# A change to a kernel

A Trainium2 kernel in Tile for eight cores. Each change is traced through the code before it is run; then its result is given, and at the end why.

## The inputs

From the reference program:

~~~python
kernel_name = 'mk_xattn_seq_d2_seqx_r4_65af5c'
~~~

The reference program's inputs, by name, type and shape, before any split over the cores:

~~~text
x: bfloat16 [4, 1024, 256]
ctx_1024: bfloat16 [4, 154, 256]
L0_xattn_Wq1: bfloat16 [256, 256]
L0_xattn_Wkv1: bfloat16 [256, 512]
L0_xattn_Wo1: bfloat16 [256, 256]
L0_xattn_bo1: bfloat16 [256]
L0_xattn_Wq2: bfloat16 [256, 256]
L0_xattn_Wkv2: bfloat16 [256, 512]
L0_xattn_Wo2: bfloat16 [256, 256]
L0_xattn_bo2: bfloat16 [256]
L0_xattn_Wff1: bfloat16 [256, 2048]
L0_xattn_bff1: bfloat16 [2048]
L0_xattn_Wff2: bfloat16 [1024, 256]
L0_xattn_bff2: bfloat16 [256]
L0_xattn_ln1_s: bfloat16 [256]
L0_xattn_ln1_b: bfloat16 [256]
L0_xattn_ln2_s: bfloat16 [256]
L0_xattn_ln2_b: bfloat16 [256]
L0_xattn_ln3_s: bfloat16 [256]
L0_xattn_ln3_b: bfloat16 [256]
L1_xattn_Wq: bfloat16 [256, 256]
L1_xattn_bq: bfloat16 [256]
L1_xattn_Wk: bfloat16 [256, 256]
L1_xattn_bk: bfloat16 [256]
L1_xattn_Wv: bfloat16 [256, 256]
L1_xattn_bv: bfloat16 [256]
~~~

## The kernel

This version passes the check below. Parts that the changes do not touch are left out, as marked.

~~~python
from collections import deque
from concourse import mybir, bass
F32 = mybir.dt.float32
BF = mybir.dt.bfloat16
I32 = mybir.dt.int32
U32 = mybir.dt.uint32
AF = mybir.ActivationFunctionType
ALU = mybir.AluOpType
AX = mybir.AxisListType
ET = mybir.EngineType
EPS = 1e-5
NK = 154
LIMIT = 60.0
def input_shard_spec():
    return {
        "x": (("core_a", "core_b"), None, None),
        "ctx_1024": (("core_a", "core_b"), None, None),
    }
class Item:
    def __init__(self, scores, act, after, pe=0.26, cost=0.905, after_pe=None, after_dve=0.0):
        self.scores, self.act, self.after = scores, act, after
        self.pe, self.cost, self.after_pe, self.after_dve = pe, cost, after_pe, after_dve
        self.stream = None
class Flow:
    SEM, SWITCH = 0.1, 0.11
    def __init__(self):
        self.pe = self.act = self.dve = 0.0
        self.streams, self.extra = [], deque()
        self.slots = deque([0.0, 0.0], maxlen=2)
        self.banks = deque([0.0, 0.0], maxlen=2)
        self.mode = None
        self.made = set()
        self.immediate = self.last = False
    def add(self, gen, rank=1, delay=0.0):
        s = [gen, self.pe + delay, rank]
        self.streams.append(s)
        return s
    def use_pe(self, dt, after, mode):
        start = max(self.pe, after) + (self.SWITCH if mode != self.mode else 0.0)
        self.mode = mode
        self.pe = start + dt
        return self.pe + self.SEM
    def step(self, s):
        try:
            y = next(s[0])
        except StopIteration:
            self.streams.remove(s)
            return
        if isinstance(y, list):
            self.extra.extend(y)
            y[-1].stream = s
            s[1] = float("inf")
            return
        pe, act, dve, lat = y
        t = s[1]
        if pe:
            t = self.use_pe(pe, max(t, self.banks[0]), "m")
        if act:
            self.act = max(self.act, t) + act
            t = self.act + self.SEM
        if dve:
            self.dve = max(self.dve, t) + dve
            t = self.dve + self.SEM
        if pe:
            self.banks.append(t)
        s[1] = t + lat if lat or s[2] else self.pe
    def need(self, stream, *what):
        while not self.made.issuperset(what):
            self.step(stream)
    def issue(self, it):
        it.scores()
        t = self.use_pe(it.pe, self.slots[0], "s")
        it.act()
        self.act = max(self.act, t) + it.cost
        end = self.act + self.SEM
        if it.after_pe is None:
            it.after()
            if it.after_dve:
                self.dve = max(self.dve, end) + it.after_dve
                end = self.dve + self.SEM
            self.slots.append(end)
        else:
            self.slots.append(end)
            self.pending.append((end, it))
        if it.stream is not None:
            it.stream[1] = end
    def run(self, items=()):
        items, self.pending = deque(items), deque()
        while items or self.extra or self.pending or self.streams:
            if not items and not self.pending and not self.last:
                self.last = True
                self.tail()
            now = self.pe + 0.02
            choice = []
            if items or self.extra:
                q = self.extra if self.extra else items
                choice.append((self.slots[0], 0, lambda: self.issue(q.popleft())))
            if self.pending:
                choice.append((self.pending[0][0], 1, self.finish))
            for s in self.streams:
                if s[1] < float("inf"):
                    choice.append((s[1], 2 + s[2], lambda s=s: self.step(s)))
            ready = [c for c in choice if c[0] <= now]
            if ready:
                min(ready, key=lambda c: (c[1], c[0]))[2]()
                continue
            t = min(c[0] for c in choice)
            self.pe = max(self.pe, t)
    def finish(self):
        end, it = self.pending.popleft()
        if it.after():
            t = self.use_pe(it.after_pe, end, "v")
            if it.after_dve:
                self.dve = max(self.dve, t) + it.after_dve
    def request(self, *its):
        if self.immediate:
            for it in its:
                it.scores()
                it.act()
                it.after()
        else:
            yield list(its)
def kernel(tc, ins, outs):
    nc = tc.nc
    pid = nc.sync.partition_id()
    half = pid % 2
    W = lambda n: ins["L0_xattn_" + n]
    L = lambda n: ins["L1_xattn_" + n]
    flow = Flow()
    lead = []
    with (
        tc.sbuf_pool(name="const", bufs=1) as cp,
        tc.sbuf_pool(name="work", bufs=1) as wk,
        tc.sbuf_pool(name="pbuf", bufs=7) as pp,
        tc.psum_pool(name="spool", bufs=2) as sp,
        tc.psum_pool(name="upool", bufs=2) as up,
        tc.psum_pool(name="mpool", bufs=2) as mp,
    ):
        mm = nc.tensor.matmul
# ... lines 140 to 142 left out
        def ps(dt=F32):
            n = 512 if dt == F32 else 1024
            if wide[0]:
                turn[0] += 1
                if turn[0] % 2:
                    return up.tile([128, n], dt, name="mu", tag="u")
            return mp.tile([128, n], dt, name="m", tag="m")
        xv = ins["x"][0]
        x_all = cp.tile([128, 8, 256], BF, name="x_all")
# ... lines 152 to 156 left out
        def colvec(name, ap, eng):
            t = cp.tile([128, 2], BF, name=name)
            eng.dma_start(out=t[:], in_=ap.rearrange("(k p) -> p k", p=128))
            return t
        def wload(name, ap, kt, n, eng):
            t = cp.tile([128, kt, n], BF, name=name)
            eng.dma_start(out=t[:], in_=ap.rearrange("(k p) n -> p k n", p=128))
            return t
        def bcast(name, ap):
            t = cp.tile([128, 256], BF, name=name)
            nc.sync.dma_start(out=t[:], in_=ap.rearrange("(o n) -> o n", o=1).broadcast_to([128, 256]))
            return t
# ... lines 169 to 172 left out
        ctx = cp.tile([128, 2, 256], BF, name="ctx")
# ... lines 174 to 179 left out
        wqL = cp.tile([128, 2, 257], BF, name="wqL")
# ... lines 181 to 185 left out
        ident = cp.tile([128, 128], BF, name="ident")
        ones = cp.tile([128, 256], BF, name="ones")
        epsc = cp.tile([128, 1], F32, name="epsc")
        mhalf = cp.tile([128, 2], F32, name="mhalf")
        va = [cp.tile([128, 2, 16, 32], BF, name=f"va{i}") for i in range(4)]
        wk1p = cp.tile([128, 2, 16, 32], BF, name="wk1p")
        wq1p = cp.tile([128, 2, 16, 32], BF, name="wq1p")
        wk2p = cp.tile([128, 2, 16, 32], BF, name="wk2p")
        wq2p = cp.tile([128, 2, 16, 32], BF, name="wq2p")
        wo1 = cp.tile([128, 4, 256], BF, name="wo1")
        wo2 = cp.tile([128, 4, 256], BF, name="wo2")
        bff1 = cp.tile([128, 2048], BF, name="bff1")
        def pad(dst, w, eng):
            eng.tensor_copy(dst[:, :, :, 0:16], w.rearrange("p k (h i) -> p k h i", i=16))
        zT = [cp.tile([128, 2, 256], BF, name=f"zT{i}") for i in range(4)]
        z1 = {}
        mv1 = cp.tile([128, 8, 2], F32, name="mv1")
        kq0 = [cp.tile([128, 2, 256], BF, name=f"kq0{g}") for g in range(4)]
        kTt = [[cp.tile([128, 2, 256], BF, name=f"kT{i}{gg}") for gg in range(2)] for i in range(1, 4)]
        q1t = [cp.tile([128, 2, 256], BF, name=f"q1{gg}") for gg in range(2)]
        qp = [cp.tile([128, 2, 4, 256], BF, name=f"qp{c}") for c in range(2)]
        def pad_q(c, gs):
            for j in range(4):
                r = slice(32 * j, 32 * j + 32)
                if c == 0:
                    for g in gs:
                        nc.vector.tensor_copy(qp[c][r, j % 2, g, :], kq0[g][r, 1, :])
                else:
                    nc.vector.tensor_copy(qp[c][r, j % 2, gs[0] : gs[-1] + 1, :], q1t[gs[0] // 2][r, :, :])
        def kT(i, g):
            return kq0[g][:, 0, :] if i == 0 else kTt[i - 1][g // 2][:, g % 2, :]
        def qT(c, g):
            return kq0[g][:, 1, :] if c == 0 else q1t[g // 2][:, g % 2, :]
        def ln1_stats(i):
            for t in range(2 * i, 2 * i + 2):
                st = wk.tile([128, 6], F32, name="st", tag="st", bufs=4)
                nc.vector.bn_stats(st[:], x_all[:, t, :])
                nc.vector.bn_aggr(mv1[:, t, :], st[:])
        def rstd_pow(var, n, tag):
            rs = wk.tile([128, n], F32, name="rs" + tag, tag="rs" + tag, bufs=2)
            ve = wk.tile([128, n], F32, name="ve" + tag, tag="ve" + tag, bufs=2)
            nc.vector.tensor_scalar(ve[:], var, EPS, None, op0=ALU.add)
            nc.gpsimd.tensor_tensor(rs[:], ve[:], mhalf[:, 0:n], op=ALU.pow)
            return rs
        def ln1_apply(i, eng, rs):
            z1[i] = wk.tile([128, 2, 256], BF, name="z1", tag="z1", bufs=2)
            for j in range(2):
                t = 2 * i + j
                eng.tensor_scalar(z1[i][:, j, :], x_all[:, t, :], mv1[:, t, 0:1], rs[:, j : j + 1], op0=ALU.subtract, op1=ALU.mult)
        def ln1_transpose(i, act=False):
            pt = ps(BF)[:, 0:512].rearrange("p (k n) -> p k n", k=2)
            for j in range(2):
                for k in range(2):
                    tp(pt[:, k, j * 128 : (j + 1) * 128], z1[i][:, j, k * 128 : (k + 1) * 128], ident[:])
            for k in range(2):
                if act and k:
                    nc.scalar.activation(zT[i][:, k, :], pt[:, k, :], AF.Identity, scale=s1f[:, k : k + 1], bias=b1f[:, k : k + 1])
                else:
                    nc.vector.tensor_scalar(zT[i][:, k, :], pt[:, k, :], s1[:, k : k + 1], b1[:, k : k + 1], op0=ALU.mult, op1=ALU.add)
        def proj(dst, parts):
            pk = ps().rearrange("p (a n) -> p a n", a=2)
            for a, (w, g, i) in enumerate(parts):
                for k in range(2):
                    mm(pk[:, a, :], lhsT=w[:, k, 4 * g : 4 * g + 4, :], rhs=zT[i][:, k, :], start=k == 0, stop=k == 1)
            return pk
        def proj_kq0(g):
            pk = proj(None, [(wk1p, g, 0), (wq1p, g, 0)])
            nc.vector.tensor_copy(kq0[g][:], pk)
            pad_q(0, [g])
            flow.made.add(("k", 0, g // 2, g))
        def proj_k(i, gg):
            pk = proj(None, [(wk1p, 2 * gg, i), (wk1p, 2 * gg + 1, i)])
            nc.vector.tensor_copy(kTt[i - 1][gg][:], pk)
            flow.made.add(("k", i, gg))
        def proj_q1(gg):
            pk = proj(None, [(wq1p, 2 * gg, 1), (wq1p, 2 * gg + 1, 1)])
            nc.vector.tensor_copy(q1t[gg][:], pk)
            pad_q(1, [2 * gg, 2 * gg + 1])
            flow.made.add(("q1", gg))
        def proj_v(i):
            pv = ps().rearrange("p (j n) -> p j n", j=2)
            for j in range(2):
                for k in range(2):
                    mm(pv[:, j, :], lhsT=zT[i][:, k, j * 128 : (j + 1) * 128], rhs=wkv1[:, k, 256:512], start=k == 0, stop=k == 1)
            nc.vector.tensor_copy(va[i][:, :, :, 0:16], pv.rearrange("p j (h d) -> p j h d", d=16))
            flow.made.add(("v", i))
        def attn1_items(n, kp_major, ub, done, shift=None):
            c, qs = n // 2, slice(n % 2 * 128, n % 2 * 128 + 128)
            order = [(g, kp) for kp in range(4) for g in range(4)] if kp_major else [(g, kp) for g in range(4) for kp in range(4)]
            utile, left = {}, {g: 4 for g in range(4)}
            span = 4 if kp_major else 2
            todo = []
            def values():
                for g, kp, pt in todo:
                    flow.need(lead[0], ("v", kp))
                    b, a = divmod(g, span)
                    if b not in utile:
                        utile[b] = up.tile([128, 512], F32, name="u", tag="u")
                    u = utile[b][:, 128 * a : 128 * a + 128]
                    for kk in range(2):
                        for j in range(4):
                            mm(
                                u[32 * j : 32 * j + 32, :],
                                lhsT=va[kp][:, kk, 4 * g + j, :],
                                rhs=pt[:, j // 2, j % 2, kk, :],
                                start=left[g] == 4 and kk == 0 and a == 0,
                                stop=left[g] == 1 and kk == 1,
                                skip_group_check=True,
                            )
                    left[g] -= 1
                for g in dict.fromkeys(g for g, _, _ in todo):
                    if g % span == span - 1 and left[g] == 0:
                        gs = list(range(g + 1 - span, g + 1))
                        nc.vector.tensor_copy(ub[:, gs[0] : g + 1, :], utile[g // span][:, 0 : 128 * span].rearrange("p (a n) -> p a n", a=span))
                        done(gs)
                todo.clear()
            def make(g, kp):
                box = {}
                def scores():
                    flow.need(lead[0], ("k", 0, g // 2, g) if kp == 0 else ("k", kp, g // 2))
                    if c == 1:
                        flow.need(lead[0], ("q1", g // 2))
                    st = sp.tile([128, 2, 2, 2, 128], F32, name="s", tag="s")
                    box["s"] = st
                    for kk in range(2):
                        for j in (0, 2, 1, 3):
                            r = slice(64 * (j // 2), 64 * (j // 2) + 64)
                            o = st[:, j // 2, j % 2, kk, :]
                            mm(o, lhsT=kT(kp, g)[r, kk * 128 : (kk + 1) * 128], rhs=qp[c][r, j % 2, g, qs], start=True, stop=shift is None)
                            if shift is not None:
                                mm(o, lhsT=shift[0][:, 4 * g + j, :], rhs=shift[1][:], start=False, stop=True)
                def act():
                    p = pp.tile([128, 2, 2, 2, 128], BF, name="p", tag="p")
                    nc.scalar.activation(p[:], box["s"][:], AF.Exp, scale=0.125)
                    box["p"] = p
                def after():
                    todo.append((g, kp, box["p"]))
                    if len(todo) < 2:
                        return False
                    values()
                    return True
                return Item(scores, act, after, after_pe=0.26, after_dve=0.35 if kp == 3 and g % span == span - 1 else 0.0)
            return [make(g, kp) for g, kp in order]
        cT = cp.tile([128, 2, 160], BF, name="cT")
        cTr = cp.tile([128, 2, 4, 32], BF, name="cTr")
        k2T = cp.tile([128, 4, 160], BF, name="k2T")
        k2r = cp.tile([128, 16, 32], BF, name="k2r")
        k2a = cp.tile([128, 2, 4, 128], BF, name="k2a")
        v2a = cp.tile([128, 16, 32], BF, name="v2a")
        v2r = cp.tile([128, 4, 128], BF, name="v2r")
        tailmask = cp.tile([128, 32], BF, name="tailmask")
        mrow = cp.tile([128, 4, 32], BF, name="mrow")
        m1T = cp.tile([128, 2, 257], BF, name="m1T")
        aL = cp.tile([128, 2, 160], BF, name="aL")
        c0 = cp.tile([128, 160], BF, name="c0")
        vL = cp.tile([128, 2, 256], BF, name="vL")
        wvLT = cp.tile([128, 2, 256], BF, name="wvLT")
        xb1 = cp.tile([128, 4, 256], F32, name="xb1")
        spread = cp.tile([16, 512], BF, name="spread")
        selh = cp.tile([128, 32], BF, name="selh")
        p3s = [cp.tile([128, 160], BF, name=f"p3{t}") for t in range(2)]
        box = {}
        def idle(n):
            d = ps()
            for _ in range(n):
                mm(d[:, 0:256], lhsT=ones[:, 0:128], rhs=ones[:], start=True, stop=True)
        def tail():
            wide[0] = True
            for s in flow.streams:
                if 1 <= s[2] < 1.5:
                    s[2] = 2.3 - s[2]
            flow.banks = deque([0.0] * 4, maxlen=4)
        flow.idle, flow.tail = idle, tail
        def pool_fills():
            g = nc.gpsimd
            g.memset(wk2p[:, :, :, 16:32], 0.0)
            pad(wk2p, wkv2[:, :, 0:256], g)
            g.memset(qp[1][:].bitcast(U32), 0)
            g.memset(k2r[:].bitcast(U32), 0)
            g.memset(k2a[:].bitcast(U32), 0)
            g.memset(v2a[:, :, 16:32], 1.0)
            g.memset(v2r[:], 0.0)
            g.memset(mrow[:], 0.0)
            g.memset(mrow[0:1, :, 0:26], 1.0)
            g.memset(c0[:], 0.0)
        def pool_late():
            g = nc.gpsimd
            for t in range(4):
                g.tensor_tensor(xb1[:, t, :], x_all[:, t, :], bo1[:], op=ALU.add)
            g.memset(spread[:], 1.0)
            g.affine_select(out=spread[:], in_=spread[:], pattern=[[1, 512]], compare_op=ALU.is_ge, fill=0.0, base=0, channel_multiplier=-32)
            g.affine_select(out=spread[:], in_=spread[:], pattern=[[-1, 512]], compare_op=ALU.is_ge, fill=0.0, base=31, channel_multiplier=32)
            g.memset(wq2p[:, :, :, 16:32], 0.0)
            pad(wq2p, wq2[:], g)
            g.memset(selh[:], 1.0)
            g.affine_select(out=selh[:], in_=selh[:], pattern=[[-32, 32]], compare_op=ALU.is_ge, fill=0.0, base=0, channel_multiplier=1)
            g.affine_select(out=selh[:], in_=selh[:], pattern=[[32, 32]], compare_op=ALU.is_ge, fill=0.0, base=31, channel_multiplier=-1)
            for v in ("s2", "b2", "s3", "b3"):
                f = cp.tile([128, 2], F32, name=v + "f")
                g.tensor_copy(f[:], box[v][:])
                box[v] = f
            for t in range(2):
                g.memset(p3s[t][:, NK:160], 0.0)
        def late_loads():
            for t, ap in ((wo1, W("Wo1")), (wo2, W("Wo2"))):
                nc.gpsimd.memset(t[:].bitcast(U32), 0)
                v = ap.rearrange("(g j i) n -> j i g n", j=4, i=16)
                for j in range(4):
                    nc.sync.dma_start(out=t[32 * j : 32 * j + 16, :, :], in_=v[j])
                if t is wo1:
                    box["s2"], box["b2"] = colvec("s2", W("ln2_s"), nc.sync), colvec("b2", W("ln2_b"), nc.sync)
            box["s3"], box["b3"] = colvec("s3", W("ln3_s"), nc.sync), colvec("b3", W("ln3_b"), nc.sync)
            box["bo2"] = bcast("bo2", W("bo2"))
            box["bff2"] = bcast("bff2", W("bff2"))
            box["wff1"] = wload("wff1", W("Wff1"), 2, 2048, nc.sync)
            box["wff2"] = wload("wff2", W("Wff2"), 8, 256, nc.sync)
            nc.gpsimd.memset(bff1[:].bitcast(U32), 0)
            nc.sync.dma_start(out=bff1[0:1, :], in_=W("bff1").rearrange("(o n) -> o n", o=1))
        def ctx_side():
            pt = ps(BF)[:, 0:320].rearrange("p (k n) -> p k n", k=2)
            for k in range(2):
# ... lines 407 to 471 left out
        mxk = cp.tile([128, 4], F32, name="mxk")
        mxq = cp.tile([128, 2], F32, name="mxq")
        mx2 = cp.tile([128, 8], F32, name="mx2")
        def norm_max(dst, srcs, n):
            sqs = []
            for ap in srcs:
                m = ap.shape[1]
                sq = wk.tile([128, m, n], BF, name="sq", tag=f"sq{m}_{n}", bufs=5 - m if m < 4 else 2)
                (nc.vector if flow.last else nc.gpsimd).tensor_tensor(sq[:], ap, ap, op=ALU.mult)
                sqs += [sq[:, a, :] for a in range(m)]
            yield 0, 0, 0.35 if flow.last else 0, 0.1 if flow.last else 2.6
            pm = ps()[:, 0:n]
            for g in range(4):
                mm(pm[32 * g : 32 * g + 32, :], lhsT=selh[:], rhs=sqs[g], start=True, stop=True)
            nc.vector.tensor_reduce(dst, pm, axis=AX.X, op=ALU.max)
            yield 0.25, 0, 0.3, 0
        def until(what):
            while what not in flow.made:
                yield 0, 0, 0, 0.5
        def guard1():
            yield from until("ctx2")
            for i in range(4):
                srcs = [kq0[g][:, 0:1, :] for g in range(4)] if i == 0 else [kTt[i - 1][gg][:] for gg in range(2)]
                yield from norm_max(mxk[:, i : i + 1], srcs, 256)
            yield from norm_max(mxq[:, 0:1], [kq0[g][:, 1:2, :] for g in range(4)], 256)
            yield from norm_max(mxq[:, 1:2], [q1t[gg][:] for gg in range(2)], 256)
            yield from norm_max(mx2[:, 0:1], [k2T[:]], 160)
        flag = cp.tile([1, 2], I32, name="flag")
        bounds = [0]
        def counted(gen):
            yield from gen
            bounds[0] += 1
            if bounds[0] == 5:
                yield from verdict()
        def verdict():
            t = wk.tile([128, 8], F32, name="vd", tag="vd")
            nc.vector.tensor_reduce(t[:, 0:1], mxk[:], axis=AX.X, op=ALU.max)
            nc.vector.tensor_reduce(t[:, 1:2], mxq[:], axis=AX.X, op=ALU.max)
            nc.vector.tensor_reduce(t[:, 2:3], mx2[:, 1:5], axis=AX.X, op=ALU.max)
            nc.vector.tensor_tensor(t[:, 3:4], t[:, 0:1], t[:, 1:2], op=ALU.mult)
            nc.vector.tensor_tensor(t[:, 4:5], mx2[:, 0:1], t[:, 2:3], op=ALU.mult)
            ok = wk.tile([128, 2], BF, name="vok", tag="vok")
            nc.vector.tensor_scalar(ok[:], t[:, 3:5], (8.0 * LIMIT) ** 2, None, op0=ALU.is_le)
            pm = ps()
            mm(pm[0:1, 0:2], lhsT=ones[:, 0:1], rhs=ok[:], start=True, stop=True)
            nok = wk.tile([1, 2], F32, name="nok", tag="nok")
            nc.vector.tensor_copy(nok[:], pm[0:1, 0:2])
            nc.vector.tensor_scalar(flag[:, 0:1], nok[:, 0:1], nok[:, 1:2], None, op0=ALU.add)
            yield 0.1, 0, 0.2, 0
        def evac(dst, src, dt, scale=None, bias=None):
            if flow.last and flow.act + dt < flow.dve + dt:
                if scale is None:
                    nc.scalar.copy(dst, src)
                else:
                    nc.scalar.activation(dst, src, AF.Identity, scale=scale, bias=bias)
                return dt, 0
            if scale is None:
                nc.vector.tensor_copy(dst, src)
            else:
                nc.vector.tensor_scalar(dst, src, scale, bias, op0=ALU.mult, op1=ALU.add)
            return 0, dt
        o_all = cp.tile([128, 4, 256], BF, name="o_all")
        every = cp.tile([128, 8, 4, 256], BF, name="every")
        def normalize(us, aT, n):
            G, T = us.shape[1], n // 128
            sm = ps()
            for t in range(T):
                for g in range(G):
                    c = 4 * (t * G + g)
                    mm(sm[:, c : c + 4], lhsT=us[:, g, t * 128 : (t + 1) * 128], rhs=ident[:, 16:128:32], start=True, stop=True)
            rc = wk.tile([128, T, 4 * G], BF, name="rc", tag=f"rc{G}{T}", bufs=3)
            with nc.allow_low_precision(reason="softmax normalizer in bf16"):
                nc.vector.reciprocal(rc[:], sm[:, 0 : 4 * T * G].rearrange("p (t h) -> p t h", t=T))
            yield 0.08, 0, 0.17, 0
            pr = ps(BF)
            for t in range(T):
                tp(pr[0 : 4 * G, t * 128 : (t + 1) * 128], rc[:, t, :], ident[:])
            rT = wk.tile([4 * G, n], BF, name="rT", tag=f"rT{G}{n}", bufs=3)
            a, d = evac(rT[:], pr[0 : 4 * G, 0:n], 0.2)
            yield 0.1, a, d, 0
            rb = ps()
            for g in range(G):
                mm(rb[:, g * n : (g + 1) * n], lhsT=spread[0 : 4 * G, g * 128 : (g + 1) * 128], rhs=rT[:], start=True, stop=True)
            nc.vector.tensor_tensor(aT, us, rb[:, 0 : G * n].rearrange("p (g n) -> p g n", g=G), op=ALU.mult)
            yield 0.07 * G, 0, 0.15 * G, 0
        def layer_norm_T(xr, s, b, zzT, sfx):
            mv = wk.tile([128, 2], F32, name="mv", tag="mv" + sfx, bufs=2)
            st = wk.tile([128, 6], F32, name="st", tag="st", bufs=4)
            nc.vector.bn_stats(st[:], xr[:])
            nc.vector.bn_aggr(mv[:], st[:])
            rs = rstd_pow(mv[:, 1:2], 1, "l" + sfx)
            yield 0.53, 0, 0.85, 0.75
            zz = wk.tile([128, 256], BF, name="zz", tag="zz" + sfx, bufs=2)
            nc.vector.tensor_scalar(zz[:], xr[:], mv[:, 0:1], rs[:], op0=ALU.subtract, op1=ALU.mult)
            yield 0, 0, 0.33, 0
            pt = ps(BF)
            for k in range(2):
                tp(pt[:, k * 128 : (k + 1) * 128], zz[:, k * 128 : (k + 1) * 128], ident[:])
            ad = [evac(zzT[:, k, :], pt[:, k * 128 : (k + 1) * 128], 0.26, s[:, k : k + 1], b[:, k : k + 1]) for k in range(2)]
            yield 0.15, ad[0][0] + ad[1][0], ad[0][1] + ad[1][1], 0
        def out_proj(aT, wo, res, xr):
            po = ps()[:, 0:256]
            for g in range(4):
                mm(po, lhsT=aT[:, g, :], rhs=wo[:, g, :], start=g == 0, stop=g == 3)
            nc.vector.tensor_tensor(xr[:], po, res, op=ALU.add)
        def post(n, aT, sel=None):
            c, t = n // 2, n % 2
            sfx = str(t)
            x1 = wk.tile([128, 256], F32, name="x1", tag="x1" + sfx)
            out_proj(aT[:], wo1, xb1[:, 2 * c + t, :], x1)
            zzT = wk.tile([128, 2, 128], BF, name="zzT", tag="zzT" + sfx, bufs=2)
            yield from layer_norm_T(x1, box["s2"], box["b2"], zzT, sfx)
            x1b = wk.tile([128, 256], F32, name="x1b", tag="x1b" + sfx)
            nc.gpsimd.tensor_tensor(x1b[:], x1[:], box["bo2"][:], op=ALU.add)
            q2 = wk.tile([128, 4, 128], BF, name="q2", tag="q2" + sfx, bufs=2)
            pq = ps().rearrange("p (g n) -> p g n", g=4)
            for g in range(4):
                for k in range(2):
                    mm(pq[:, g, :], lhsT=wq2p[:, k, 4 * g : 4 * g + 4, :], rhs=zzT[:, k, :], start=k == 0, stop=k == 1)
            a, d = evac(q2[:], pq, 0.55)
            yield 0.53, a, d, 0
            mT = None
            yield from until("ctx2")
            if sel is None:
                flow.add(counted(norm_max(mx2[:, 1 + n : 2 + n], [q2[:]], 128)), rank=3)
            else:
                m2 = wk.tile([128, 16], BF, name="m2", tag="m2")
                for h in range(16):
                    r = slice(32 * (h % 4), 32 * (h % 4) + 32)
                    sx = ps()[:, 0:NK]
                    mm(sx, lhsT=q2[r, h // 4, :], rhs=k2T[r, h // 4, 0:NK], start=True, stop=True)
                    nc.vector.tensor_reduce(m2[:, h : h + 1], sx, axis=AX.X, op=ALU.max, negate=True)
                pt = ps(BF)[0:16, 0:128]
                tp(pt, m2[:], ident[:])
                mT = wk.tile([16, 128], BF, name="mT2", tag="mT2")
                nc.vector.tensor_copy(mT[:], pt)
            last = mT is None
            pr = wk.tile([128, 4, 128], BF, name="pr", tag="pr" + sfx)
            sr = ps().rearrange("p (g n) -> p g n", g=4)
            for g in range(4):
                mm(sr[:, g, :], lhsT=k2r[:, 4 * g : 4 * g + 4, :], rhs=q2[:, g, :], start=True, stop=last)
                if not last:
                    mm(sr[:, g, :], lhsT=spread[:, g * 128 : (g + 1) * 128], rhs=mT[:], start=False, stop=True)
            nc.scalar.activation(pr[:], sr, AF.Exp, scale=0.125)
            yield 0.27, 0.48, 0, 0
            p2 = []
            def make(gg):
                bx = {}
                def scores():
                    s = sp.tile([128, 2, 4, 128], F32, name="s", tag="s")
                    bx["s"] = s
                    for a in range(2):
                        g = 2 * gg + a
                        for j in (0, 2, 1, 3):
                            r = slice(64 * (j // 2), 64 * (j // 2) + 64)
                            mm(s[:, j // 2, 2 * a + j % 2, :], lhsT=k2a[r, j % 2, g, :], rhs=q2[r, g, :], start=True, stop=last)
                            if not last:
                                mm(s[:, j // 2, 2 * a + j % 2, :], lhsT=sel[:, 4 * g + j, :], rhs=mT[:], start=False, stop=True)
                def act():
                    p = pp.tile([128, 2, 4, 128], BF, name="p", tag="p")
                    nc.scalar.activation(p[:], bx["s"][:], AF.Exp, scale=0.125)
                    p2.append(p)
                return Item(scores, act, lambda: None)
            yield from flow.request(make(0), make(1))
            us = wk.tile([128, 4, 128], BF, name="us2", tag="us2" + sfx, bufs=2)
            u = ps().rearrange("p (g n) -> p g n", g=4)
            for g in range(4):
                mm(u[:, g, :], lhsT=v2r[:, g, :], rhs=pr[:, g, :], start=g == 0, stop=True, skip_group_check=True)
            for g in range(4):
                for j in range(4):
                    mm(u[32 * j : 32 * j + 32, g, :], lhsT=v2a[:, 4 * g + j, :], rhs=p2[g // 2][:, j // 2, 2 * (g % 2) + j % 2, :], start=False, stop=True, skip_group_check=True)
            a, d = evac(us[:], u, 0.55)
            yield 0.55, a, d, 0
            aT2 = wk.tile([128, 4, 128], BF, name="aT2", tag="aT2" + sfx)
            yield from normalize(us[:], aT2[:], 128)
            x2 = wk.tile([128, 256], F32, name="x2", tag="x2" + sfx)
            out_proj(aT2[:], wo2, x1b[:], x2)
            zzT = wk.tile([128, 2, 128], BF, name="zzT", tag="zzT" + sfx, bufs=2)
            yield from layer_norm_T(x2, box["s3"], box["b3"], zzT, sfx)
            x2b = wk.tile([128, 256], F32, name="x2b", tag="x2b" + sfx)
            nc.gpsimd.tensor_tensor(x2b[:], x2[:], box["bff2"][:], op=ALU.add)
            hT = wk.tile([128, 8, 128], BF, name="hT", tag="hT" + sfx, bufs=2)
            def make_ff(fp):
                bx = {}
                def scores():
                    pf = sp.tile([128, 2, 4, 128], F32, name="s", tag="s")
                    bx["s"] = pf
                    for w, off in ((0, 1024), (1, 0)):
                        for i in range(2):
                            col = off + (2 * fp + i) * 128
                            mm(pf[:, w, i, :], lhsT=bff1[:, col : col + 128], rhs=ones[:, 0:128], start=True, stop=False)
                            for k in range(2):
                                mm(pf[:, w, i, :], lhsT=box["wff1"][:, k, col : col + 128], rhs=zzT[:, k, :], start=False, stop=k == 1)
                def act():
                    th = wk.tile([128, 2, 128], BF, name="th", tag="th" + sfx, bufs=2)
                    nc.scalar.activation(th[:], bx["s"][:, 0, 0:2, :], AF.Tanh, scale=0.851)
                    bx["th"] = th
                def after():
                    a = wk.tile([128, 2, 128], BF, name="ga", tag="ga" + sfx, bufs=2)
                    nc.vector.scalar_tensor_tensor(a[:], bx["th"][:], 1.0, bx["s"][:, 0, 0:2, :], op0=ALU.add, op1=ALU.mult)
                    nc.vector.tensor_tensor(hT[:, 2 * fp : 2 * fp + 2, :], a[:], bx["s"][:, 1, 0:2, :], op=ALU.mult)
                return Item(scores, act, after, pe=0.8, cost=0.265, after_dve=0.68)
            for fp in range(4):
                yield from flow.request(make_ff(fp))
            x3b = wk.tile([128, 256], BF, name="x3b", tag="x3b" + sfx)
            pf = ps()[:, 0:256]
            for f in range(8):
                mm(pf, lhsT=hT[:, f, :], rhs=box["wff2"][:, f, :], start=f == 0, stop=f == 7)
            nc.vector.scalar_tensor_tensor(x3b[:], pf, 0.5, x2b[:], op0=ALU.mult, op1=ALU.add)
            yield 1.05, 0, 0.34, 0
            pt = ps(BF)[:, 0:256]
            for k in range(2):
                tp(pt[:, k * 128 : (k + 1) * 128], x3b[:, k * 128 : (k + 1) * 128], ident[:])
            x3T = wk.tile([128, 256], BF, name="x3T", tag="x3T" + sfx)
            a, d = evac(x3T[:], pt, 0.3)
            yield 0.15, a, d, 0
            yield from until("ctx")
            s = ps()[:, 0:NK]
            mm(s, lhsT=ones[:, 0:128], rhs=c0[:, 0:NK], start=True, stop=False)
            for k in range(2):
                mm(s, lhsT=x3T[:, k * 128 : (k + 1) * 128], rhs=aL[:, k, 0:NK], start=False, stop=k == 1)
            nm = wk.tile([128, 1], F32, name="nm", tag="nm" + sfx)
            nc.vector.tensor_reduce(nm[:], s, axis=AX.X, op=ALU.max, negate=True)
            p3 = p3s[t]
            sm = wk.tile([128, 1], F32, name="sm", tag="sm" + sfx)
            nc.scalar.activation(p3[:, 0:NK], s, AF.Exp, bias=nm[:], accum_out=sm[:])
            ri = wk.tile([128, 1], F32, name="ri", tag="ri" + sfx)
            nc.vector.reciprocal(ri[:], sm[:])
            yield 0.25, 0.4, 0.35, 0.2
            pt2 = ps(BF)
            tp(pt2[:, 0:128], p3[:, 0:128], ident[:])
            tp(pt2[0:32, 128:256], p3[:, 128:160], ident[:])
            p3T = wk.tile([128, 256], BF, name="p3T", tag="p3T" + sfx)
            evac(p3T[:, 0:128], pt2[:, 0:128], 0.15)
            a, d = evac(p3T[0:32, 128:256], pt2[0:32, 128:256], 0.15)
            yield 0.15, 2 * a, 2 * d, 0
            pf2 = ps()[:, 0:256]
            mm(pf2, lhsT=p3T[:, 0:128], rhs=vL[:, 0, :], start=True, stop=False)
            mm(pf2, lhsT=p3T[0:32, 128:256], rhs=vL[0:32, 1, :], start=False, stop=True)
            nc.vector.scalar_tensor_tensor(o_all[:, 2 * c + t, :], pf2, ri[:], x3b[:], op0=ALU.mult, op1=ALU.add)
            yield 0.27, 0, 0.34, 0
        ub = [cp.tile([128, 4, 128], BF, name=f"ub{n}") for n in range(4)]
        aT = [cp.tile([128, 4, 128], BF, name=f"aT{n}") for n in range(4)]
        s1f = cp.tile([128, 2], F32, name="s1f")
        b1f = cp.tile([128, 2], F32, name="b1f")
        def finish_groups(n):
            count = [0]
            def after(gs):
                us, dst = ub[n][:, gs[0] : gs[-1] + 1, :], aT[n][:, gs[0] : gs[-1] + 1, :]
                def run():
                    yield 0, 0, 0, 0.9
                    yield from until("late")
                    yield from normalize(us, dst, 128)
                    count[0] += len(gs)
                    if count[0] == 4:
                        flow.add(post(n, aT[n]), rank=1.3 - 0.1 * n if flow.last else 1 + 0.1 * n)
                flow.add(run(), rank=1)
            return after
        rs = {}
        def first():
            def stats(i):
                ln1_stats(i)
                rs[i] = rstd_pow(mv1[:, 2 * i : 2 * i + 2, 1], 2, f"p{i}")
# ... lines 735 to 773 left out
        with tc.manual_schedule(engines={ET.PE, ET.Activation, ET.DVE, ET.Pool}):
# ... lines 775 to 792 left out
            sd = wk.tile([128, 2], F32, name="sd", tag="sd")
            nc.scalar.activation(sd[:], mv1[:, 0:2, 1], AF.Sqrt, bias=epsc[:])
            dummy = wk.tile([128, 1], F32, name="dummy", tag="dummy")
            nc.scalar.activation(dummy[:], epsc[:], AF.Exp)
            rs0 = wk.tile([128, 2], F32, name="rsq", tag="rsq")
            pad(wk1p, wkv1[:, :, 0:256], nc.vector)
            nc.vector.reciprocal(rs0[:], sd[:])
            ln1_apply(0, nc.vector, rs0)
            ln1_transpose(0, act=True)
            idle(4)
            pk = proj(None, [(wk1p, 0, 0), (wq1p, 0, 0)])
            idle(10)
            nc.vector.tensor_copy(kq0[0][:, 0, :], pk[:, 0, :])
# ... lines 806 to 808 left out
            wide[0] = False
            lead.append(flow.add(first(), rank=0))
            items = [it for pair in zip(*(attn1_items(n, True, ub[n], finish_groups(n)) for n in range(2))) for it in pair]
            ahead = items[1].scores
            def second():
                ahead()
                proj_kq0(1)
                proj_v(0)
                ln1_stats(1)
                rs[1] = rstd_pow(mv1[:, 2:4, 1], 2, "p1")
                flow.pe += 1.0
                flow.dve += 2.8
            items[1].scores = second
            flow.add(counted(guard1()), rank=3, delay=28.0)
            for n in range(2, 4):
                items += attn1_items(n, False, ub[n], finish_groups(n))
            flow.pe = flow.act = 9.3
            flow.dve = 9.6
            flow.run(items)
            assert bounds[0] == 5
        count = nc.values_load(flag[0:1, 0:1], min_val=0, max_val=256)
        with tc.If(count < 256):
            flow.immediate = True
            sel = cp.tile([16, 16, 128], BF, name="sel")
            nc.gpsimd.memset(sel[:], 1.0)
            nc.gpsimd.affine_select(out=sel[:], in_=sel[:], pattern=[[-1, 16], [0, 128]], compare_op=ALU.is_equal, fill=0.0, base=0, channel_multiplier=1)
            for n in range(4):
                c, qs = n // 2, slice(n % 2 * 128, n % 2 * 128 + 128)
                m1 = wk.tile([128, 16], BF, name="m1", tag="m1")
                for h in range(16):
                    r = slice(32 * (h % 4), 32 * (h % 4) + 32)
                    s = sp.tile([128, 4, 256], F32, name="s", tag="s")
                    for i in range(4):
                        mm(s[:, i, :], lhsT=qT(c, h // 4)[r, qs], rhs=kT(i, h // 4)[r, :], start=True, stop=True)
                    nc.vector.tensor_reduce(m1[:, h : h + 1], s[:].rearrange("p a n -> p (a n)"), axis=AX.X, op=ALU.max, negate=True)
                pt = ps(BF)[0:16, 0:128]
                tp(pt, m1[:], ident[:])
                mT = wk.tile([16, 128], BF, name="mT", tag="mT")
                nc.vector.tensor_copy(mT[:], pt)
                for it in attn1_items(n, False, ub[n], lambda gs: None, (sel, mT)):
                    it.scores()
                    it.act()
                    it.after()
                for _ in normalize(ub[n][:], aT[n][:], 128):
# ... lines 853 to 865 left out
~~~

## The check

Each version is built for the chip and then run in the instruction-level simulator with its race detector on. The run must end, and the outputs must be finite and agree with the reference within bounds. A version can fail by a data race, a semaphore race, a deadlock, NaN or inf, wrong values, a read of memory that it has not written, or a refusal by the build. The simulator fills memory that was never written with NaN and refuses most reads of bytes that still belong to an earlier tile. Tile gives a tile its slot at its first write; tiles of one tag take their slots in the order in which the code first writes them, while other ready work may be reordered; a deadlock over slots is found when the kernel is built.

## Change 1, to the kernel above

~~~diff
--- before.py
+++ after.py
@@ -28,7 +28,7 @@
         self.streams, self.extra = [], deque()
         self.slots = deque([0.0, 0.0], maxlen=2)
         self.banks = deque([0.0, 0.0], maxlen=2)
-        self.mode = None
+        self.mode, self.since = None, 0
         self.made = set()
         self.immediate = self.last = False
     def add(self, gen, rank=1, delay=0.0):
@@ -69,6 +69,7 @@
             self.step(stream)
     def issue(self, it):
         it.scores()
+        self.since += 1
         t = self.use_pe(it.pe, self.slots[0], "s")
         it.act()
         self.act = max(self.act, t) + it.cost
@@ -91,21 +92,29 @@
                 self.last = True
                 self.tail()
             now = self.pe + 0.02
-            choice = []
-            if items or self.extra:
-                q = self.extra if self.extra else items
-                choice.append((self.slots[0], 0, lambda: self.issue(q.popleft())))
-            if self.pending:
-                choice.append((self.pending[0][0], 1, self.finish))
-            for s in self.streams:
-                if s[1] < float("inf"):
-                    choice.append((s[1], 2 + s[2], lambda s=s: self.step(s)))
-            ready = [c for c in choice if c[0] <= now]
-            if ready:
-                min(ready, key=lambda c: (c[1], c[0]))[2]()
-                continue
-            t = min(c[0] for c in choice)
-            self.pe = max(self.pe, t)
+            queue = self.extra if self.extra else items
+            stages = [s for s in self.streams if s[1] < float("inf")]
+            ready = [s for s in stages if s[1] <= now]
+            score = bool(queue) and self.slots[0] <= now
+            value = bool(self.pending) and self.pending[0][0] <= now
+            batch = not items or self.mode == "m" or self.since >= 2
+            if score and self.act - self.pe < 0.75:
+                self.issue(queue.popleft())
+            elif ready and self.mode == "m":
+                self.step(min(ready, key=lambda s: (s[2], s[1])))
+                self.since = 0
+            elif score:
+                self.issue(queue.popleft())
+            elif value:
+                self.finish()
+            elif ready and batch:
+                self.step(min(ready, key=lambda s: (s[2], s[1])))
+                self.since = 0
+            else:
+                times = [self.slots[0]] if queue else []
+                times += [self.pending[0][0]] if self.pending else []
+                times += [s[1] for s in stages if batch or s[1] > now]
+                self.pe = max(self.pe, min(times))
     def finish(self):
         end, it = self.pending.popleft()
         if it.after():
@@ -343,7 +352,7 @@
         xb1 = cp.tile([128, 4, 256], F32, name="xb1")
         spread = cp.tile([16, 512], BF, name="spread")
         selh = cp.tile([128, 32], BF, name="selh")
-        p3s = [cp.tile([128, 160], BF, name=f"p3{t}") for t in range(2)]
+        p3s = [cp.tile([128, 160], BF, name=f"p3{t}") for t in range(4)]
         box = {}
         def idle(n):
             d = ps()
@@ -384,7 +393,7 @@
                 f = cp.tile([128, 2], F32, name=v + "f")
                 g.tensor_copy(f[:], box[v][:])
                 box[v] = f
-            for t in range(2):
+            for t in range(4):
                 g.memset(p3s[t][:, NK:160], 0.0)
         def late_loads():
             for t, ap in ((wo1, W("Wo1")), (wo2, W("Wo2"))):
@@ -581,7 +590,7 @@
             out_proj(aT[:], wo1, xb1[:, 2 * c + t, :], x1)
             zzT = wk.tile([128, 2, 128], BF, name="zzT", tag="zzT" + sfx, bufs=2)
             yield from layer_norm_T(x1, box["s2"], box["b2"], zzT, sfx)
-            x1b = wk.tile([128, 256], F32, name="x1b", tag="x1b" + sfx)
+            x1b = wk.tile([128, 256], F32, name="x1b", tag="x1b" + sfx, bufs=2)
             nc.gpsimd.tensor_tensor(x1b[:], x1[:], box["bo2"][:], op=ALU.add)
             q2 = wk.tile([128, 4, 128], BF, name="q2", tag="q2" + sfx, bufs=2)
             pq = ps().rearrange("p (g n) -> p g n", g=4)
@@ -606,7 +615,7 @@
                 mT = wk.tile([16, 128], BF, name="mT2", tag="mT2")
                 nc.vector.tensor_copy(mT[:], pt)
             last = mT is None
-            pr = wk.tile([128, 4, 128], BF, name="pr", tag="pr" + sfx)
+            pr = wk.tile([128, 4, 128], BF, name="pr", tag="pr" + sfx, bufs=2)
             sr = ps().rearrange("p (g n) -> p g n", g=4)
             for g in range(4):
                 mm(sr[:, g, :], lhsT=k2r[:, 4 * g : 4 * g + 4, :], rhs=q2[:, g, :], start=True, stop=last)
@@ -642,13 +651,13 @@
                     mm(u[32 * j : 32 * j + 32, g, :], lhsT=v2a[:, 4 * g + j, :], rhs=p2[g // 2][:, j // 2, 2 * (g % 2) + j % 2, :], start=False, stop=True, skip_group_check=True)
             a, d = evac(us[:], u, 0.55)
             yield 0.55, a, d, 0
-            aT2 = wk.tile([128, 4, 128], BF, name="aT2", tag="aT2" + sfx)
+            aT2 = wk.tile([128, 4, 128], BF, name="aT2", tag="aT2" + sfx, bufs=2)
             yield from normalize(us[:], aT2[:], 128)
-            x2 = wk.tile([128, 256], F32, name="x2", tag="x2" + sfx)
+            x2 = wk.tile([128, 256], F32, name="x2", tag="x2" + sfx, bufs=2)
             out_proj(aT2[:], wo2, x1b[:], x2)
             zzT = wk.tile([128, 2, 128], BF, name="zzT", tag="zzT" + sfx, bufs=2)
             yield from layer_norm_T(x2, box["s3"], box["b3"], zzT, sfx)
-            x2b = wk.tile([128, 256], F32, name="x2b", tag="x2b" + sfx)
+            x2b = wk.tile([128, 256], F32, name="x2b", tag="x2b" + sfx, bufs=2)
             nc.gpsimd.tensor_tensor(x2b[:], x2[:], box["bff2"][:], op=ALU.add)
             hT = wk.tile([128, 8, 128], BF, name="hT", tag="hT" + sfx, bufs=2)
             def make_ff(fp):
@@ -673,7 +682,7 @@
                 return Item(scores, act, after, pe=0.8, cost=0.265, after_dve=0.68)
             for fp in range(4):
                 yield from flow.request(make_ff(fp))
-            x3b = wk.tile([128, 256], BF, name="x3b", tag="x3b" + sfx)
+            x3b = wk.tile([128, 256], BF, name="x3b", tag="x3b" + sfx, bufs=2)
             pf = ps()[:, 0:256]
             for f in range(8):
                 mm(pf, lhsT=hT[:, f, :], rhs=box["wff2"][:, f, :], start=f == 0, stop=f == 7)
@@ -682,7 +691,7 @@
             pt = ps(BF)[:, 0:256]
             for k in range(2):
                 tp(pt[:, k * 128 : (k + 1) * 128], x3b[:, k * 128 : (k + 1) * 128], ident[:])
-            x3T = wk.tile([128, 256], BF, name="x3T", tag="x3T" + sfx)
+            x3T = wk.tile([128, 256], BF, name="x3T", tag="x3T" + sfx, bufs=2)
             a, d = evac(x3T[:], pt, 0.3)
             yield 0.15, a, d, 0
             yield from until("ctx")
@@ -690,18 +699,18 @@
             mm(s, lhsT=ones[:, 0:128], rhs=c0[:, 0:NK], start=True, stop=False)
             for k in range(2):
                 mm(s, lhsT=x3T[:, k * 128 : (k + 1) * 128], rhs=aL[:, k, 0:NK], start=False, stop=k == 1)
-            nm = wk.tile([128, 1], F32, name="nm", tag="nm" + sfx)
+            nm = wk.tile([128, 1], F32, name="nm", tag="nm" + sfx, bufs=2)
             nc.vector.tensor_reduce(nm[:], s, axis=AX.X, op=ALU.max, negate=True)
-            p3 = p3s[t]
-            sm = wk.tile([128, 1], F32, name="sm", tag="sm" + sfx)
+            p3 = p3s[n]
+            sm = wk.tile([128, 1], F32, name="sm", tag="sm" + sfx, bufs=2)
             nc.scalar.activation(p3[:, 0:NK], s, AF.Exp, bias=nm[:], accum_out=sm[:])
-            ri = wk.tile([128, 1], F32, name="ri", tag="ri" + sfx)
+            ri = wk.tile([128, 1], F32, name="ri", tag="ri" + sfx, bufs=2)
             nc.vector.reciprocal(ri[:], sm[:])
             yield 0.25, 0.4, 0.35, 0.2
             pt2 = ps(BF)
             tp(pt2[:, 0:128], p3[:, 0:128], ident[:])
             tp(pt2[0:32, 128:256], p3[:, 128:160], ident[:])
-            p3T = wk.tile([128, 256], BF, name="p3T", tag="p3T" + sfx)
+            p3T = wk.tile([128, 256], BF, name="p3T", tag="p3T" + sfx, bufs=2)
             evac(p3T[:, 0:128], pt2[:, 0:128], 0.15)
             a, d = evac(p3T[0:32, 128:256], pt2[0:32, 128:256], 0.15)
             yield 0.15, 2 * a, 2 * d, 0
~~~

### Trace

1. Diff in order.
   - `Flow.__init__` gains `since`; `issue` increments it. Python state only.
   - `run` picks among score, stream step, value and time advance with an if-chain in place of the `choice` list. This reorders emission only.
   - `p3s` grows from 2 to 4 tiles [128,160] BF, and the `pool_late` memset loop follows it.
   - Tags `x1b`, `pr`, `aT2`, `x2`, `x2b`, `x3b`, `x3T`, `nm`, `sm`, `ri`, `p3T` (each + sfx) go to `bufs=2`.
   - `p3 = p3s[t]` becomes `p3s[n]`.

2. Can the new loop spin or take `min` of nothing? The else branch is reached with score and value false, and with no ready stream whenever `batch` holds. So `slots[0]`, `pending[0][0]` and every admitted stream time exceed `now = pe + 0.02`, and `pe` moves forward.
   `times` empty needs no queue, no pending and no admitted stage. If `items` is empty, `batch` is True and all finite stages enter. A stage is infinite only while its requested item sits in `extra`, which makes `queue` non-empty. If `items` is non-empty, `slots[0]` is in `times`. No Python failure and no endless loop.

3. Does an `until` stream loop for ever in mode "m"? `yield 0, 0, 0, 0.5` sets its time to `s[1]` + 0.5, so after some trips it passes `now`. The rank-0 lead goes before it when ready, and `need` steps the lead by force. The awaited marks depend on left-out lines of `first` and `ctx_side`, whose content the diff does not touch.

4. Slots of `p` (7): can values fall too far behind? The branch `ready and self.mode == "m"` now comes before value, so starvation is the question.
   First trip: an issue calls `use_pe(..., "s")`, so the mode is "s" afterwards and the stream branch before value is off. Starting with both slots ready, a second issue may follow; then `slots[0]` is the end of the first, about 1.0 ahead of its PE time (0.905 + 0.1), while the second score costs 0.26. Score is then false and value drains every pending entry whose end has passed. `finish` sets mode "v", even if `need` set "m" inside, because `use_pe(it.after_pe, end, "v")` comes after.
   So after a drain at most two entries have future ends; a long "m" run makes those ready and is ended by another one or two issues, then a drain. Pending peaks near 4.
   `todo` holds one tile per `attn1_items` call, so two while n=0 and n=1 interleave: 4 + 2 = 6, within 7.

5. Middle trip: `post` items also take `p`. Two posts may each have two requested items in `extra`, four tiles. The four issues are paced by the two `s` slots, and attention pending drains between them, leaving about one in `todo` plus up to two fresh. That gives 7. After two issues `since >= 2` makes `batch` true, and a post whose second exp has ended is stepped in the next gap, about 0.38 of each 0.905, emitting the matmuls that read `p2`.
   If an eighth is nevertheless asked for, is that a cycle? The eighth exp waits on Activation; PE can still run the next score, since `s` has a second slot freed by the seventh exp, and then reach the values or the `u` matmuls that free the oldest `p`. A cycle through the `s` slots needs two further scores before any release. The printed rules make this unlikely, though the exact order with unseen `first` stages cannot be walked.

6. Last trip, the tail. `last` is set when `items` and `pending` are empty, as in the earlier loop, so `wide` never shares tag "u" with a live attention accumulator. `tail` turns ranks around (1.0 to 1.3, 1.2 to 1.1), so post 2 may catch or pass post 0 on the same sfx.
   Which tags of post 0 and post 2 can be live together? Those raised to two cover x1b, pr, aT2, x2, x2b, x3b, x3T, nm, sm, ri and p3T: exactly two posts share a sfx, so two slots serve any interleaving.
   `x1` stays at one: post 0's last read is the `x1b` add, emitted one layer norm after its start, while post 2 starts only after the sixteen items of n=2. `q2`, `us2`, `hT`, `th`, `ga` already have two.

7. `zzT` and `mv` are allocated twice per post with two slots. In order 0a, 0b, 2a, 2b: 0a is freed by the `pq` matmuls, so 2a has a place beside 0b; 2a is freed by its own `pq` before 2b is written. With slots taken from free ones, 2b reuses 2a's place even while 0b still serves the feed-forward. In order 0a, 2a, 0b, 2b, each "a" dies before its "b". No three are live.

8. `sq4_128` has two slots and up to four `counted(norm_max(...))` streams of rank 3. Three first steps before any second step would hold back the third square until a later matmul. Post 0 and post 1 register theirs well before post 2, and rank 3 runs in gaps where other streams wait on their latencies; the old loop had the same lowest rank. The first two would have to stay unstepped through sixteen items. A small residue remains.

9. `p3s[n]`: columns NK..160 of all four are zeroed in `pool_late`, and columns 0..NK are written by the exp before `tp(pt2[0:32, 128:256], p3[:, 128:160], ...)`. `finish_groups` waits `until("late")` before any post. That mark's setter is left out, but the memset loop sits in the same function as the `s2f` copies already used. The fallback calls need only n 0..3. Names p30..p33 are distinct from `p3T`.

10. Values and PSUM. `values` still takes pending in FIFO order, so `left[g] == 4 and kk == 0 and a == 0` starts each bank once. By the Trainium skill's PSUM page a start clears bits over the whole bank and quadrant; `a == 0` for kp_major is g=0, emitted first at kp=0, and FIFO keeps that. Stream steps allocate and evacuate their `ps()` tiles inside one step, so reordering steps cannot interleave groups in a bank. The `u` group in `post` is also emitted whole in one step.

11. Space. Growth per partition: five tags of 1024 B for two sfx, 10240; x3b, x3T, p3T 512 each for two, 3072; p3s 640; small columns. About 14 KiB. The total cannot be formed because loads are left out; the printed tiles add to roughly 197 KiB, against about 208 KiB usable per the SBUF page.

12. Weighing. No certain fault was met. The reorder changes emission only, and dependencies follow the tiles. The riskiest access is post 2's reuse of post 0's sfx tiles after the rank turn, closed by `bufs=2` on the tags live across yields and by `p3s[n]`. Next is the seven-slot `p`, bounded because every issue sets mode "s" and lets values drain. The forecast is a pass, with a slot deadlock as the main alternative.

Verdict before the run: it passes the check (chance of passing: 81 in 100).

### Result

The version passed the check.

## Why change 1 passed

A near version deadlocked:

~~~text
concourse.bass_interp.DeadlockException: Deadlock detected!
Tile x1b_2118 (needed by I-2119, InstTensorTensor from kernel.py::594) is waiting for a slot of tag 'x1b0' of pool 'work' (bufs=1); all of that tag's slots are held by x1b_1824.
If the tiles on a line above must be live at the same time, raise bufs= for their tag or give some of them another tag.
Core 0, ins I-2179, InstTensorTensor from kernel.py::237 deadlocked waiting for instruction I-2119, InstTensorTensor from kernel.py::594 to start in instruction I-2179
Core 0, ins I-2246, InstTensorScalarPtr from kernel.py::574 deadlocked waiting for instruction I-2179, InstTensorTensor from kernel.py::237 to complete in instruction I-2246
[cut]
~~~

From that version to this one (the hunks that bear on the fault; 7 others are left out):

~~~diff
--- before.py
+++ after.py
@@ -591,5 +591,5 @@
             zzT = wk.tile([128, 2, 128], BF, name="zzT", tag="zzT" + sfx, bufs=2)
             yield from layer_norm_T(x1, box["s2"], box["b2"], zzT, sfx)
-            x1b = wk.tile([128, 256], F32, name="x1b", tag="x1b" + sfx)
+            x1b = wk.tile([128, 256], F32, name="x1b", tag="x1b" + sfx, bufs=2)
             nc.gpsimd.tensor_tensor(x1b[:], x1[:], box["bo2"][:], op=ALU.add)
             q2 = wk.tile([128, 4, 128], BF, name="q2", tag="q2" + sfx, bufs=2)
@@ -652,11 +652,11 @@
             a, d = evac(us[:], u, 0.55)
             yield 0.55, a, d, 0
-            aT2 = wk.tile([128, 4, 128], BF, name="aT2", tag="aT2" + sfx)
+            aT2 = wk.tile([128, 4, 128], BF, name="aT2", tag="aT2" + sfx, bufs=2)
             yield from normalize(us[:], aT2[:], 128)
-            x2 = wk.tile([128, 256], F32, name="x2", tag="x2" + sfx)
+            x2 = wk.tile([128, 256], F32, name="x2", tag="x2" + sfx, bufs=2)
             out_proj(aT2[:], wo2, x1b[:], x2)
             zzT = wk.tile([128, 2, 128], BF, name="zzT", tag="zzT" + sfx, bufs=2)
             yield from layer_norm_T(x2, box["s3"], box["b3"], zzT, sfx)
-            x2b = wk.tile([128, 256], F32, name="x2b", tag="x2b" + sfx)
+            x2b = wk.tile([128, 256], F32, name="x2b", tag="x2b" + sfx, bufs=2)
             nc.gpsimd.tensor_tensor(x2b[:], x2[:], box["bff2"][:], op=ALU.add)
             hT = wk.tile([128, 8, 128], BF, name="hT", tag="hT" + sfx, bufs=2)
~~~

The most exposed place is a post of chunk n=2 or n=3 overlapping the post of n=0 or n=1 that has the same `sfx`, since `c, t = n // 2, n % 2` gives n and n+2 the same tags. The new `run` order lets the later post write its tiles before the earlier post has emitted its last reads. `x1b` is the longest-lived of them: written after the first layer norm, last read at `out_proj(aT2[:], wo2, x1b[:], x2)`.

The near version kept `bufs=1` there. Its message says x1b_2118 waits for a slot of 'x1b0', and x1b_1824 holds the only one. The writer, I-2119, is the `x1b` add on Pool. The next line blames I-2179, a tensor_tensor from the `rstd_pow` line, also on Pool, which waits for I-2119 to start. I-2246 then waits for I-2179 to complete; it is likely the `zz` tensor_scalar of a layer norm. The holder's release is likely behind that chain; the rest of the message is cut.

The rule, from the message: tiles live together need as many slots. The line is `tag="x1b" + sfx, bufs=2`: two posts share a sfx, so two slots serve any interleaving. The other raised tags whose tiles stay live across a yield follow the same reasoning, and `p3s[n]` gives each post a tile of its own; that each was needed is not run.

On a chip. No chip run of this version is shown, and a pass in the simulator leaves that open.

The trace in hindsight. Step 6 decided it: it asks which sfx tags can be live in two posts and counts "exactly two posts share a sfx". That is the near version's fault and its closing line.

Statement of step 6, "post 2 starts only after the sixteen items of n=2", holds, since `finish_groups` adds the post only at `count[0] == 4`. The step looks at the tail, but the code also lets post 2 be stepped among the items of n=3, which follow those of n=2 in the list, while post 0 may be unfinished.

Step 4 is inexact where it says that `finish` sets mode "v": it does so only when `it.after()` returns true, on every second entry of one `attn1_items` call, and otherwise leaves the mode as it was. The bound on `p` does not turn on that.

Steps 5 and 8 left a seven-slot `p` and `sq4_128` doubt; the pass settles both for this build order. Steps 3 and 9 rested on left-out setters.

To carry over. When a change reorders how generator stages are emitted, list every tag whose tile stays live across a yield, count how many tiles of that tag can be live together in the new order, and give it that many slots or give some of them another tag.
